# A change to a kernel

A Trainium2 kernel in raw Bass. Each change is traced through the code before it is run; then its result is given, and at the end why.

## The kernel

This version passes the check below. Parts that the changes do not touch are left out, as marked.

~~~python
from contextlib import ExitStack
import concourse.bass as bass
from concourse import mybir
ALU = mybir.AluOpType
ACT = mybir.ActivationFunctionType
F32 = mybir.dt.float32
F16 = mybir.dt.float16
BF16 = mybir.dt.bfloat16
I32 = mybir.dt.int32
U8 = mybir.dt.uint8
AX = mybir.AxisListType.X
P = 128
B, S, D, H, M = 2, 1024, 256, 16, 77
# ... lines 14 to 18 left out
CT = 4
R = CT * P
NCH = T // CT
CB = NCH // B
# ... lines 23 to 34 left out
COLS = ["L0_xattn_g_q", "L0_xattn_g_c", "L1_xattn_bq", "L1_xattn_bk", "L2_xattn_bq", "L2_xattn_bk",
        "L3_xattn_ln1_g", "L3_xattn_ln1_b", "L3_xattn_ln2_g", "L3_xattn_ln2_b", "L3_xattn_ln3_g", "L3_xattn_ln3_b"]
COL_B1 = len(COLS)
COL_FB1 = COL_B1 + F2 // D
NCOL = COL_FB1 + F3 // D
ROWS = ["L0_xattn_g_out", "L1_xattn_bv", "L2_xattn_bv", "L2_xattn_bo", "L2_xattn_b2",
        "L3_xattn_a1_bo", "L3_xattn_a2_bo", "L3_xattn_ff_b2"]
DELTAS = ["L3_xattn_d_q1", "L3_xattn_d_k1", "L3_xattn_d_v1", "L3_xattn_d_w1",
# ... lines 43 to 47 left out
def program(nc, a, out, scratch):
    with ExitStack() as ctx:
        def sb(name, shape, dt=F32):
            return ctx.enter_context(nc.sbuf_tensor(name, shape, dt))
        def ps(name, shape, dt=F32):
            return ctx.enter_context(nc.psum_tensor(name, shape, dt))
        def sem(name):
            return ctx.enter_context(nc.semaphore(name))
        X = sb("X", [P, T, D])
# ... lines 57 to 59 left out
        W = {n: spare[:, i * DC * D:(i + 1) * DC * D].rearrange("p (k n) -> p k n", k=DC) for i, n in enumerate(WEIGHTS[0:8])}
# ... lines 61 to 67 left out
        rows = {n: sb("row_" + n, [P, D]) for n in ROWS}
        delta = sb("delta", [P, 8])
# ... lines 70 to 73 left out
        vecs = sb("vecs", [NCOL, D])
        cols = sb("cols", [P, DC, NCOL])
# ... lines 76 to 81 left out
        keep_i = sb("keep_i", [T, P], I32)
        keep_r = sb("keep_r", [T, P])
        kmask_u = sb("kmask_u", [P, B, M], U8)
        kmask = sb("kmask", [P, B, M])
# ... lines 86 to 113 left out
        AT1 = sb("AT1", [P, DC, R])
        QT = sb("QT", [P, DC, R])
        GL = QT
        vt = QT[0:M, 0, :]
        def stage(u):
            return (QT[:], AT1[:], QTr[:].rearrange("p (k j) c q -> p k (j c q)", k=2))[u // 2][:, u % 2, :]
        E = sb("E", [P, 2, H * M])
        ET_space = sb("ET", [P, NG, G * P])
        ET = ET_space[0:M]
        ET16 = ET.rearrange("p g n -> p (g n)").bitcast(BF16)[:, 0:NG * G * P].rearrange("p (g n) -> p g n", g=NG)
        mx = sb("mx", [P, 2, H])
        mx3 = sb("mx3", [P, 2, H])
        sm = sb("sm", [P, 2, H])
        rec = sb("rec", [P, 2, H])
        on = sb("on", [P, D])
        OT = sb("OT", [P, DC, P])
        junk = XT[:, 0, :].rearrange("p (i d) -> p i d", i=2)
        ss = sb("ss", [P, T])
        ssz = sb("ssz", [P, T])
        bst = sb("bst", [P, 2, 6])
        mvt = sb("mvt", [P, 2, 2])
        mv = [sb(f"mv{i}", [P, T, 2]) for i in range(3)]
        ms = [sb(f"ms{i}", [P, T]) for i in range(5)]
        rstd = [sb(f"rstd{i}", [P, T]) for i in range(5)]
        et_all = ET_space[:].rearrange("p g n -> p (g n)")
        QM = et_all[:, 0:S].bitcast(BF16).rearrange("p (h q) -> p h q", h=H)
        PT = et_all[:, S:2 * S].bitcast(BF16).rearrange("p (i n) -> p i n", i=2)
        EX = spare.rearrange("p (i n) -> p i n", i=SAB)
        E4 = [E[:, 0, :], E[:, 1, :], spare[:, 0:H * M], spare[:, H * M:2 * H * M]]
        e_all = E[:].rearrange("p i n -> p (i n)")
        RN = e_all[:, 0:SAB * S // 2].bitcast(F16).rearrange("p (i n) -> p i n", i=SAB)
        nmx = sb("nmx", [P, 2])
        nms = sb("nms", [P, 2])
        rsum = sb("rsum", [P, SAB])
        rrec = sb("rrec", [P, SAB])
        rfac = sb("rfac", [P, SAB])
        SP = ps("SP", [P, NG, 512])
        TP = ps("TP", [P, 2, 512])
        MP = ps("MP", [P, 2, 512])
        TP16 = [TP[:, i, :].bitcast(F16) for i in range(2)]
        KV_BANKS = [MP, TP]
        WT_BANKS = [TP[:, 0, :], MP[:, 0, :], MP[:, 1, :]]
        block = ctx.enter_context(nc.Block())
        names = {}
        def sm_(name):
            if name not in names:
                names[name] = sem(name)
            return names[name]
        xrow = a["x"].rearrange("b s d -> (b s) d").rearrange("(t p) d -> p t d", p=P)
        orow = out.rearrange("b s d -> (b s) d").rearrange("(t p) d -> p t d", p=P)
        srow = scratch.rearrange("b m q -> b (m q)").rearrange("b (t p d) -> b p t d", p=P, d=D)
# ... lines 165 to 171 stand in the diff
                self.quant = i == 3
            SHARED = ("xn", "xtp", "xt", "qp", "q", "sp", "mx", "sub", "sum", "pr", "rn", "exp", "vc", "trp", "et", "pv", "ot")
            def s(self, name):
                return sm_(f"att_{name}" if name in self.SHARED else f"l{self.i}_{name}")
            def k(self, t):
                return self.i * T + t
        AHEAD = 2
        def row(x, t):
            if isinstance(t, int):
                return x[:, t, :]
            return x[:, bass.ds(t, 1), :].rearrange("p o d -> p (o d)")
        def one(x, t):
            return x[:, t:t + 1] if isinstance(t, int) else x[:, bass.ds(t, 1)]
        def tiles(eng, emit):
            for t in range(CT):
                emit(t, t)
            with eng.Fori(1, NCH - 1) as n:
                for r in range(CT):
                    emit(n * CT + r, r)
            for t in range(T - CT, T):
                emit(t, t % CT)
        def within(t, off):
            return not isinstance(t, int) or 0 <= t + off < T
        def neighbour(chain, c, t, r, off):
            if isinstance(t, int):
                c, u = c + (t + off) // T, (t + off) % T
                return (chain[c], u, u % CT) if 0 <= c < len(chain) else None
            return chain[c], t + off, (r + off) % CT
        L0 = Cross(0, W["L0_xattn_Wq"], W["L0_xattn_Wo"], None, KB[0])
        L1 = Cross(1, WT["L1_xattn_Wq"], None, None, KB[1])
        L2 = Cross(2, W["L2_xattn_Wq"], W["L2_xattn_Wo"], None, KB[0])
        L3 = Cross(3, W["L3_xattn_a2_wq"], W["L3_xattn_a2_wo"], None, KB3)
        CHAIN = [L0, L1, L2]
        @block.sync
        def _(sp):
# ... lines 207 to 222 stand in the diff
            sp.dma_start(W2, a["L2_xattn_W2"].rearrange("(k p) n -> p k n", p=P)).then_inc(s_in["w2"], 16)
            for n in WEIGHTS[13:]:
                sp.dma_start(W[n][:], a[n].rearrange("(k p) n -> p k n", p=P)).then_inc(s_in["w3"], 16)
            for c in range(NCH):
                b, h = c // CB, c % CB
                sp.wait_ge(L1.s("ot"), L1.k(CT * (c + 1)))
                sp.dma_start(scratch[b].rearrange("(k p) q -> p k q", p=P)[:, :, h * R:(h + 1) * R], AT1[:]).then_inc(sm_("at_out"), 16)
                if h == CB - 1:
                    sp.wait_ge(sm_("at_out"), 16 * (c + 1))
                    sp.dma_start(A2[:, b * TB:(b + 1) * TB, :], srow[b]).then_inc(sm_("a2_in"), 16)
            sp.wait_ge(sm_("m_yp"), T)
            sp.dma_start(FW1, a["L3_xattn_ff_w1"].rearrange("(k p) n -> p k n", p=P)).then_inc(s_in["wbig"], 16)
            for c in range(NCH):
                sp.wait_ge(sm_("f_x"), CT * (c + 1))
                sp.dma_start(orow[:, c * CT:(c + 1) * CT, :], X[:, c * CT:(c + 1) * CT, :]).then_inc(sm_("stored"), 16)
            sp.wait_ge(sm_("stored"), 16 * NCH)
        @block.gpsimd
        def _(pool):
            g = nc.gpsimd
            g.memset(ident[:], 0.0).then_inc(sm_("id0"), 1)
            g.memset(ident16[:], 0.0).then_inc(sm_("id0"), 1)
            g.memset(head_of[:], 1.0).then_inc(sm_("id0"), 1)
            pool.wait_ge(sm_("id0"), 3)
            for m in (ident, ident16):
                g.affine_select(out=m[:], in_=m[:], compare_op=ALU.not_equal, fill=1.0, base=0,
                                pattern=[[-1, P]], channel_multiplier=1).then_inc(sm_("ident"), 1)
            g.affine_select(out=head_of[:], in_=head_of[:], compare_op=ALU.is_ge, fill=0.0, base=0,
                            pattern=[[-HD, HH]], channel_multiplier=1).then_inc(sm_("ho"), 1)
            pool.wait_ge(sm_("ho"), 1)
            g.affine_select(out=head_of[:], in_=head_of[:], compare_op=ALU.is_ge, fill=0.0, base=HD - 1,
                            pattern=[[HD, HH]], channel_multiplier=-1).then_inc(sm_("ho"), 1)
            g.memset(cst[:, 0:T], -0.5).then_inc(sm_("cst"), 1)
            g.memset(cst[:, T:T + 1], ROUND).then_inc(sm_("cst"), 1)
            g.memset(ones16[:], 1.0).then_inc(sm_("cst"), 1)
            g.memset(VC[:], 0.0).then_inc(sm_("cst"), 1)
            g.memset(VC16[:], 0.0).then_inc(sm_("cst"), 1)
            pool.wait_ge(sm_("cst"), 5)
            pool.wait_ge(sm_("css"), B)
            g.tensor_scalar(crs[:], css[:], 1.0 / D, 1e-6, ALU.mult, ALU.add).then_inc(sm_("crs"), 1)
            pool.wait_ge(sm_("crs"), 1)
            g.tensor_tensor(crs[:], crs[:], cst[0:M, 0:B], ALU.pow).then_inc(sm_("crs"), 1)
            def powers(ready, count, i, src, mean, eps, t0=0, t1=T):
                pool.wait_ge(ready, count)
                g.tensor_scalar(ms[i][:, t0:t1], src[:, t0:t1], mean, eps, ALU.mult, ALU.add)
                g.drain()
                g.tensor_tensor(rstd[i][:, t0:t1], ms[i][:, t0:t1], cst[:, t0:t1], ALU.pow).then_inc(sm_("rstd"), 1)
            def probabilities(L, t, r):
                e = E4[r].rearrange("p (h m) -> p h m", h=H)
                pool.wait_ge(L.s("pr"), L.k(t) + 1)
                if L.quant and within(t, -2):
                    pool.wait_ge(L.s("trp"), (L.k(t) - 1) * NG)
                mm = g.tensor_tensor(e, e, rec[:, r % 2, :].unsqueeze(2).broadcast_to((P, H, M)), ALU.mult)
# ... lines 275 to 319 left out
        def _(pe):
            pe.wait_ge(sm_("ident"), 2)
            pe.wait_ge(s_in["small"], 16 * (len(COLS) + 2))
            for k in range(DC):
                pe.transpose(SP[:, 3, k * NCOL:(k + 1) * NCOL], vecs[:, k * P:(k + 1) * P], ident[0:NCOL, 0:NCOL])
            pe.wait_ge(s_in["ctx"], 16)
# ... lines 326 to 355 left out
            def other_layers():
                pe.wait_ge(s_in["kv"], 16 * 6)
                pe.wait_ge(s_in["wq1"], 16)
                pe.wait_ge(sm_("kt"), 2)
                pe.wait_ge(sm_("vv"), 1)
                for i, n in enumerate(("L1_xattn_Wq", "L1_xattn_Wk", "L1_xattn_Wv")):
# ... lines 362 to 377 left out
            pe.wait_ge(s_in["kv0"], 32)
            keys_and_values(0)
            pe.wait_ge(s_in["w0"], 32)
# ... lines 381 to 385 left out
            def query_projection(L, t, half):
                if L is L2 and half == 0 and isinstance(t, int) and t == 0:
                    pe.wait_ge(s_in["w2"], 64)
# ... lines 389 to 397 left out
            def scores(L, t, r, half):
# ... lines 399 to 414 left out
                if half:
                    mm.then_inc(L.s("sp"), 1)
            def heads_of(g):
                return [g // 2 * HH + 2 * q + g % 2 for q in range(G)]
            def e_transposes(L, t, r, g):
# ... lines 420 to 422 left out
                for q, h in enumerate(heads_of(g)):
# ... lines 424 to 426 left out
            def values(L, t, r, g):
# ... lines 428 to 432 left out
                for q, h in enumerate(heads_of(g)):
# ... lines 434 to 500 left out
            def chunks(emit):
                emit(0)
                with pe.Fori(1, NCH - 1) as n:
                    emit(n)
                emit(NCH - 1)
            cross(CHAIN)
            def mlp_chunk(n):
# ... lines 508 to 516 left out
                if not (isinstance(n, int) and n == NCH - 1):
# ... lines 518 to 522 left out
            pe.wait_ge(s_in["w3"], 16 * len(WEIGHTS[13:]))
            pe.wait_ge(sm_("m_x"), T)
            def qkv_chunk(n):
# ... lines 526 to 541 left out
                if not (isinstance(n, int) and n == NCH - 1):
# ... lines 543 to 545 left out
            pe.wait_ge(sm_("a_rd"), 6 * NCH)
            pe.wait_ge(sm_("a_q"), 6 * NCH)
# ... lines 548 to 581 left out
                pe.wait_ge(sm_("sa_ot"), t + 1)
                for k in range(DC):
                    mm = pe.matmul(MP[:, 1, 0:D], OT[:, k, :], W["L3_xattn_a1_wo"][:, k, :], start=k == 0, stop=k == DC - 1)
                mm.then_inc(sm_("sa_yp"), 1)
            def sa_tile(b, t, before):
                for h in range(H):
                    sa_scores(b, t, h)
                    if before is not None:
                        if h == 6:
                            sa_out_transposes(t - 1)
                        if h == 9:
                            sa_out_projection(t - 1)
                    if h >= 3:
                        sa_transposes(t, h - 3)
                    elif before is not None:
                        sa_transposes(t - 1, h - 3 + H)
                    if h >= 4:
                        sa_values(b, t, h - 4)
                    elif before is not None:
                        sa_values(before, t - 1, h - 4 + H)
            for b in range(B):
                sa_tile(b, b * TB, b - 1 if b else None)
                with pe.Fori(b * TB + 1, (b + 1) * TB) as t:
                    sa_tile(b, t, b)
            for h in range(H, H + 4):
                if h < H + 3:
                    sa_transposes(T - 1, h - 3)
                sa_values(B - 1, T - 1, h - 4)
            sa_out_transposes(T - 1)
            sa_out_projection(T - 1)
            pe.wait_ge(sm_("sa_x"), T)
            cross([L3])
            pe.wait_ge(s_in["wbig"], 16)
            def ff_chunk(n):
                pe.wait_ge(sm_("f_xt"), DC * (n + 1))
                if isinstance(n, int) and n == 0:
                    pe.wait_ge(L3.s("z"), T)
                for f in range(F2 // P):
                    for half in (1, 0):
                        if not isinstance(n, int) or n or f >= 2:
                            pe.wait_ge(sm_("f_h" if half == 0 else "f_g"), n * (F2 // P) + f - 1)
                        for k in range(DC):
                            mm = pe.matmul(SP[:, 2 * (f % 2) + half, :], FW1[:, k, half * F2 + f * P:half * F2 + (f + 1) * P], XT[:, k, :],
                                           start=k == 0, stop=k == DC - 1)
                        mm.then_inc(sm_("f_hp"), 1)
                if not (isinstance(n, int) and n == NCH - 1):
                    chunk_transposes(sm_("f_xn"), n + 2, sm_("f_xtp"))
                pe.wait_ge(sm_("f_h"), (n + 1) * (F2 // P))
                mlp_out(n, W["L3_xattn_ff_w2"], sm_("f_x"), sm_("f_yp"))
            chunk_transposes(sm_("f_xn"), 1, sm_("f_xtp"))
            chunks(ff_chunk)
# ... lines 633 to 648 stand in the diff
            act.wait_ge(sm_("cT_p"), 1)
            s.activation(cols[:].rearrange("p k n -> p (k n)"), SP[:, 3, 0:DC * NCOL], ACT.Copy).then_inc(sm_("cols"), 1)
            s.activation(cT[:].rearrange("p k n -> p (k n)"), MP[:, 0, 0:DC * B * M], ACT.Copy).then_inc(sm_("cT"), 1)
            act.wait_ge(sm_("cols"), 1)
            act.wait_ge(sm_("cT_p"), 2)
            for k in range(DC):
                s.activation(cnT[:, k, :], MP[:, 1, k * B * M:(k + 1) * B * M], ACT.Copy, scale=col("L0_xattn_g_c", k)).then_inc(sm_("cT"), 1)
            act.wait_ge(sm_("cst"), 5)
            def evacuate_keys(i):
                act.wait_ge(sm_("kt_p"), i + 1)
                for h in range(DC):
                    src = KV_BANKS[i % 2][:, 0, h * B * M:(h + 1) * B * M]
                    if i == 0:
                        mm = s.activation(KT[i][:, h, :], src, ACT.Copy)
                    elif i == 3:
                        mm = s.activation(KT[i][:, h, :], src, ACT.Identity, scale=inv[:, 5:6], bias=cst[:, T:T + 1])
                    else:
                        mm = s.activation(KT[i][:, h, :], src, ACT.Relu if i == 1 else ACT.Identity, bias=col(f"L{i}_xattn_bk", h))
                    mm.then_inc(sm_("kt"), 1)
            def square_input(t):
                if t >= 2:
                    act.wait_ge(sm_("ss"), t - 1)
                s.activation(junk[:, t % 2, :], X[:, t, :], ACT.Square, accum_out=ss[:, t:t + 1]).then_inc(sm_("ss"), 1)
            def other_layers():
# ... lines 673 to 679 stand in the diff
                evacuate_keys(2)
                act.wait_ge(sm_("inv"), 1)
                evacuate_keys(3)
                act.wait_ge(sm_("keep_p"), 1)
                s.activation(keep[:], MP[:, 0, 0:T], ACT.Copy).then_inc(sm_("keep"), 1)
            evacuate_keys(0)
            def evacuate_xt(ready, ready_n, done, scale=None, bias=None):
                act.wait_ge(ready, ready_n)
                for k in range(DC):
                    if scale is None:
                        mm = s.activation(XT[:, k, :], TP[:, k, :], ACT.Copy)
                    elif bias is None:
                        mm = s.activation(XT[:, k, :], TP[:, k, :], ACT.Copy, scale=col(scale, k))
                    else:
                        mm = s.activation(XT[:, k, :], TP[:, k, :], ACT.Identity, scale=col(scale, k), bias=col(bias, k))
                    mm.then_inc(done, 1)
            def evacuate_input(L, t):
                act.wait_ge(L.s("xtp"), L.k(t) + 1)
                for k in range(DC):
                    src = TP[:, 1, k * P:(k + 1) * P]
                    if L.i == 0:
                        mm = s.activation(XTt[:, k, :], src, ACT.Copy, scale=col("L0_xattn_g_q", k))
                    elif L.i == 3:
                        mm = s.activation(XTt[:, k, :], src, ACT.Identity, scale=col("L3_xattn_ln2_g", k), bias=col("L3_xattn_ln2_b", k))
                    elif k == 0:
                        mm = s.activation(XTt[:].rearrange("p k n -> p (k n)"), TP[:, 1, 0:DC * P], ACT.Copy)
                mm.then_inc(L.s("xt"), 1)
            def evacuate_queries(L, t, r):
                act.wait_ge(L.s("qp"), L.k(t) + 1)
                for h in range(DC):
                    src, dst = SP[:, 3, h * P:(h + 1) * P], QTr[:, r, h, :]
                    if L.i == 0:
                        if h == 0:
                            mm = s.activation(QTr[:, r], SP[:, 3, 0:DC * P].rearrange("p (k n) -> p k n", k=DC), ACT.Copy)
                    elif L.i == 3:
                        if h == 0:
                            mm = s.activation(QTr[:, r], SP[:, 3, 0:DC * P].rearrange("p (k n) -> p k n", k=DC), ACT.Identity,
                                              scale=inv[:, 4:5], bias=cst[:, T:T + 1])
                    else:
                        mm = s.activation(dst, src, ACT.Relu if L.i == 1 else ACT.Identity, bias=col(f"L{L.i}_xattn_bq", h))
                mm.then_inc(L.s("qe" if L.quant else "q"), 1)
            def evacuate_output(L, t, r):
                act.wait_ge(L.s("pv"), L.k(t) + 1)
                src = MP[:, 0, 0:DC * P].rearrange("p (k n) -> p k n", k=DC)
                if L.i != 1:
                    s.activation(OT[:], src, ACT.Copy, scale=out_scale[:, 1:2] if L.quant else 1.0).then_inc(L.s("ot"), 1)
                    return
                if r == 0 and within(t, -CT):
                    act.wait_ge(sm_("at_out"), t * (16 // CT))
                s.activation(AT1[:, :, r * P:(r + 1) * P], src, ACT.Copy).then_inc(L.s("ot"), 1)
            def exponentials(L, t, r):
                act.wait_ge(L.s("sub"), L.k(t) + 1)
                scale = one(keep, t) if L.i == 1 else {0: SCALE, 2: SCALE, 3: sim_scale[:, 1:2]}[L.i]
                s.activation(E4[r], E4[r], ACT.Exp, scale=scale).then_inc(L.s("exp"), 1)
            def square(t, r):
                if within(t, -2):
                    act.wait_ge(sm_("ssz"), t - 1)
                act.wait_ge(L0.s("z"), t + 1)
                s.activation(junk[:, r % 2, :], row(X, t), ACT.Square, accum_out=one(ssz, t)).then_inc(sm_("ssz"), 1)
            def cross(chain):
                for t in range(AHEAD + 1):
                    evacuate_input(chain[0], t)
                    evacuate_queries(chain[0], t, t)
                for t in range(AHEAD - 1):
                    exponentials(chain[0], t, t)
                if chain is CHAIN:
                    other_layers()
                def tile(c, t, r):
                    L = chain[c]
                    ahead, fresh, before, done = (neighbour(chain, c, t, r, off) for off in (AHEAD - 1, AHEAD + 1, -1, -2))
                    if ahead:
                        exponentials(*ahead)
                    if before:
                        evacuate_output(*before)
                    if fresh:
                        evacuate_input(*fresh[:2])
                    for g in range(NG):
                        act.wait_ge(L.s("trp"), L.k(t) * NG + g + 1)
                        if L.quant:
                            s.activation(ET16[:, g, :], TP16[g % 2][0:M, 0:G * P], ACT.Copy, bias=-HROUND).then_inc(L.s("et"), 1)
                        else:
                            s.activation(ET[:, g, :], TP[0:M, g % 2, :], ACT.Copy).then_inc(L.s("et"), 1)
                        if g == 2 and fresh:
                            evacuate_queries(*fresh)
                    if done and done[0] is L0:
                        square(*done[1:])
# ... lines 766 to 772 stand in the diff
            act.wait_ge(sm_("ssz"), T)
            def act_chunks(emit):
                emit(0)
                with act.Fori(1, NCH - 1) as n:
                    emit(n)
                emit(NCH - 1)
            def mlp_chunk(n):
                for f in range(F2 // P):
                    act.wait_ge(sm_("m_hp"), n * (F2 // P) + f + 1)
                    s.activation(hT[:, f, :], SP[:, f % 4, :], ACT.Gelu_apprx_tanh, bias=col(COL_B1 + f // DC, f % DC)).then_inc(sm_("m_h"), 1)
                if not (isinstance(n, int) and n == NCH - 1):
                    evacuate_xt(sm_("m_xtp"), n + 2, sm_("m_xt"))
            evacuate_xt(sm_("m_xtp"), 1, sm_("m_xt"))
            act_chunks(mlp_chunk)
            def qkv_chunk(n):
                for u in range(3 * DC):
                    act.wait_ge(sm_("a_p"), n * 6 + u + 1)
                    if not isinstance(n, int) or n:
                        act.wait_ge(sm_("a_q"), n * 6 + u - 5)
                    bank = SP[:, u, :] if u < 4 else MP[:, u - 4, :]
                    s.activation(stage(u), bank, ACT.Identity, scale=inv[:, u // DC:u // DC + 1], bias=cst[:, T:T + 1]).then_inc(sm_("a_rd"), 1)
                if not (isinstance(n, int) and n == NCH - 1):
                    evacuate_xt(sm_("a_xtp"), n + 2, sm_("a_xt"), "L3_xattn_ln1_g", "L3_xattn_ln1_b")
            evacuate_xt(sm_("a_xtp"), 1, sm_("a_xt"), "L3_xattn_ln1_g", "L3_xattn_ln1_b")
            act_chunks(qkv_chunk)
            def sa_exponentials(t, h):
                k = t * H + h
                act.wait_ge(sm_("sa_nms"), k + 1)
                if not (isinstance(t, int) and k < SAB):
                    act.wait_ge(sm_("sa_rn"), k - SAB + 1)
                s.activation(EX[:, h % SAB, :], SP[:, 2 * (h % 2):2 * (h % 2) + 2, :].rearrange("p a n -> p (a n)"), ACT.Exp,
                             bias=nms[:, h % 2:h % 2 + 1], scale=sim_scale[:, 0:1],
                             accum_out=rsum[:, h % SAB:h % SAB + 1]).then_inc(sm_("sa_exp"), 1)
            def sa_evacuate_output(t):
                act.wait_ge(sm_("sa_otp"), t + 1)
                s.activation(OT[:].rearrange("p k n -> p (k n)"), MP[:, 1, 0:DC * P], ACT.Copy).then_inc(sm_("sa_ot"), 1)
            for h in range(H):
                sa_exponentials(0, h)
            with act.Fori(1, T) as t:
                for h in range(H):
                    if h == 8:
                        sa_evacuate_output(t - 1)
                    sa_exponentials(t, h)
            sa_evacuate_output(T - 1)
            cross([L3])
            def ff_chunk(n):
                for f in range(F2 // P):
                    act.wait_ge(sm_("f_hp"), (n * (F2 // P) + f) * 2 + 1)
                    if not isinstance(n, int) or n or f >= 2:
                        act.wait_ge(sm_("f_h"), n * (F2 // P) + f - 1)
                    s.activation(GL[:, f % 2, :], SP[:, 2 * (f % 2) + 1, :], ACT.Gelu, bias=col(COL_FB1 + 4 + f // DC, f % DC)).then_inc(sm_("f_g"), 1)
                if not (isinstance(n, int) and n == NCH - 1):
# ... lines 825 to 828 left out
        def _(dve):
# ... lines 830 to 841 left out
            dve.wait_ge(s_in["kmask"], 16)
            link(v.tensor_copy(kmask[:], kmask_u[:]))
            link(v.tensor_reduce(anykey[:], kmask[:], AX, ALU.max))
            link(v.tensor_scalar(kbias[:], kmask[0:1].unsqueeze(2).broadcast_to((1, B, GS, M)), -1.0, -NEG, ALU.add, ALU.mult))
            def block_diagonal(i, dst, part=None):
                dve.wait_ge(sm_("kt"), DC * (i + 1))
                for b in range(B):
                    for k in range(DC):
                        if part not in (None, b * DC + k):
                            continue
                        mm = v.tensor_tensor(dst[:, b, k], KT[i][:, k, b * M:(b + 1) * M].unsqueeze(1).broadcast_to((P, HH, M)),
                                             head_of[:].unsqueeze(2).broadcast_to((P, HH, M)), ALU.mult)
# ... lines 854 to 857 left out
            def context_values(i):
                dve.wait_ge(sm_("vv_p"), i + 1)
                src = KV_BANKS[i % 2][0:M, 1, :].rearrange("p (b d) -> p b d", b=B)
                if i < 3:
# ... lines 862 to 867 left out
                    for b in range(B):
                        mm = v.tensor_tensor(dst[:, b], src[:, b], rows[f"L{i}_xattn_bv"][0:M], ALU.add)
# ... lines 870 to 876 left out
            def other_layers():
                dve.wait_ge(s_in["mask"], 16 * (len(DELTAS) + 1 + len(ROWS)))
                link(v.reciprocal(inv[:], delta[:]))
# ... lines 880 to 882 left out
                link(v.tensor_tensor(tmp2[:], delta[:, 0:8:4], delta[:, 1:8:4], ALU.mult))
                link(v.tensor_scalar(sim_scale[:], tmp2[:], SCALE, None, ALU.mult))
                link(v.tensor_tensor(out_scale[:], delta[:, 2:8:4], delta[:, 3:8:4], ALU.mult))
                link(v.tensor_copy(keep_r[:], keep_i[:]))
# ... lines 887 to 899 left out
            def max_and_shift(L, t, r):
                dve.wait_ge(L.s("sp"), L.k(t) + 1)
# ... lines 902 to 907 left out
                for (src, dst), d in zip(split(E4[r]), ms_):
                    mm = v.tensor_tensor(dst, src, d.unsqueeze(d.ndim).broadcast_to(tuple(dst.shape)), ALU.subtract)
# ... lines 910 to 921 left out
            def residual(L, t):
                dve.wait_ge(L.s("yp"), t + 1)
                v.tensor_tensor(row(X, t), MP[:, 1, 0:D], row(X, t), ALU.add).then_inc(L.s("z"), 1)
            def head_sums(L, t, r):
                e = E4[r].rearrange("p (h m) -> p h m", h=H)
                dve.wait_ge(L.s("exp"), L.k(t) + 1)
                v.tensor_reduce(sm[:, r % 2, :], e, AX, ALU.add).then_inc(L.s("sum"), 1)
                dve.wait_ge(L.s("sum"), L.k(t) + 1)
                if not L.quant:
                    if L.i or within(t, -2):
                        dve.wait_ge(L.s("rn"), L.k(t) - 1)
                    v.reciprocal(rec[:, r % 2, :], sm[:, r % 2, :]).then_inc(L.s("pr"), 1)
                    return
                v.reciprocal(mx3[:, r % 2, :], sm[:, r % 2, :]).then_inc(L.s("rec3"), 1)
                dve.wait_ge(L.s("rec3"), t + 1)
                dve.wait_ge(L.s("rn"), L.k(t) - 1)
                v.tensor_scalar(rec[:, r % 2, :], mx3[:, r % 2, :], inv[:, 7:8], None, ALU.mult).then_inc(L.s("pr"), 1)
            def clip_probabilities(t, r):
                dve.wait_ge(L3.s("rn"), L3.k(t) + 1)
                v.tensor_scalar(E16[:, r % 2, :], E16[:, r % 2, :], HROUND + 255.0, None, ALU.min).then_inc(L3.s("clip"), 1)
            def query_input(L, t, r):
                x = row(X, t)
                if within(t, -CT):
                    dve.wait_ge(L.s("xtp"), L.k(t) - CT + 1)
                if L.i == 0:
                    v.tensor_scalar(xn[:, r, :], x, one(rstd[0], t), None, ALU.mult).then_inc(L.s("xn"), 1)
                elif L.i == 1:
                    v.scalar_tensor_tensor(out=xn[:, r, :], in0=x, scalar=one(rstd[1], t), in1=rows["L0_xattn_g_out"][:],
                                           op0=ALU.mult, op1=ALU.mult).then_inc(L.s("xn"), 1)
                    v.drain()
                    v.tensor_copy(x, xn[:, r, :]).then_inc(sm_("x1"), 1)
                elif L.i == 2:
                    v.tensor_tensor(xn[:, r, :], row(A2, t), x, ALU.add).then_inc(L.s("xn"), 1)
                    dve.wait_ge(L.s("xn"), L.k(t) + 1)
                    v.tensor_tensor(x, xn[:, r, :], rows["L2_xattn_bo"][:], ALU.add)
                else:
                    v.tensor_scalar(xn[:, r, :], x, one(mv[1][:, :, 0], t), one(rstd[3], t), ALU.subtract, ALU.mult).then_inc(L.s("xnn"), 1)
                    dve.wait_ge(L.s("xnn"), t + 1)
                    v.tensor_tensor(x, x, rows["L3_xattn_a2_bo"][:], ALU.add).then_inc(L.s("xn"), 1)
            def quantise_queries(t, r):
                dve.wait_ge(L3.s("qe"), t + 1)
                v.tensor_scalar(QTr[:, r], QTr[:, r], -ROUND, -128.0, ALU.add, ALU.max).then_inc(L3.s("qc"), 1)
                dve.wait_ge(L3.s("qc"), t + 1)
                v.tensor_scalar(QT2[:, r], QTr[:, r], 127.0, None, ALU.min).then_inc(L3.s("q"), 1)
            def statistics(t, r, i):
                v.drain()
                v.bn_stats(bst[:, r % 2, :], row(X, t))
                v.drain()
                v.bn_aggr(mvt[:, r % 2, :], bst[:, r % 2, :])
                v.drain()
                v.tensor_copy(row(mv[i], t), mvt[:, r % 2, :]).then_inc(sm_(f"mv{i}"), 1)
# ... lines 973 to 978 stand in the diff
                            dve.wait_ge(sm_("rstd"), 3)
                        if not isinstance(t, int) and r == 0:
                            dve.wait_ge(sm_("rstd"), 4)
                    if L is L2:
                        if isinstance(t, int) and t == 0:
                            dve.wait_ge(sm_("a2_in"), 16)
                            dve.wait_ge(sm_("x1"), T)
                        if not isinstance(t, int) and r == 0:
                            dve.wait_ge(sm_("a2_in"), 16 * B)
                    query_input(L, t, r)
                first = chain[0]
                for t in range(AHEAD + 2):
                    inputs(first, t, t % CT)
                if first.quant:
                    for t in range(AHEAD + 1):
                        quantise_queries(t, t)
                for t in range(AHEAD):
                    max_and_shift(first, t, t)
                if chain is CHAIN:
                    other_layers()
                chunk_values(first, 0)
                head_sums(first, 0, 0)
                def finish(L, t, r):
                    if L.wo is not None:
                        residual(L, t)
                    if L.quant:
                        statistics(t, r, 2)
                def tile(c, t, r):
                    L = chain[c]
                    done, after, ahead, fresh, new = (neighbour(chain, c, t, r, off) for off in (-2, 1, AHEAD, AHEAD + 1, AHEAD + 2))
                    if r == 0 and (c or within(t, -1)):
                        chunk_values(L, t)
                    if done:
                        finish(*done)
                    if new:
                        inputs(*new)
                    if L.quant:
                        clip_probabilities(t, r)
                    if ahead:
                        max_and_shift(*ahead)
                    if after:
                        head_sums(*after)
                    if L.quant and fresh:
                        quantise_queries(*fresh[1:])
                    if isinstance(t, int) and L is L0 and t < CT:
                        block_diagonal(1, KB[1], r)
                    if isinstance(t, int) and L is L0 and t >= CT:
                        block_diagonal(3, KB3, r)
                    if isinstance(t, int) and L is L1 and t < CT:
                        block_diagonal(2, KB[0], r)
                for c in range(len(chain)):
                    tiles(dve, lambda t, r, c=c: tile(c, t, r))
                finish(chain[-1], T - 2, CT - 2)
                finish(chain[-1], T - 1, CT - 1)
            def dve_chunks(emit):
                emit(0)
                with dve.Fori(1, NCH - 1) as n:
                    emit(n)
# ... lines 1037 to 1043 stand in the diff
                if not isinstance(n, int) or n:
                    dve.wait_ge(sm_("m_xtp"), n)
                v.tensor_copy(xn[:], chunk_of(X, n)).then_inc(sm_("m_xn"), 1)
                dve.wait_ge(sm_("m_xn"), n + 1)
                v.tensor_tensor(chunk_of(X, n), xn[:], rows["L2_xattn_b2"][:].unsqueeze(1).broadcast_to((P, CT, D)), ALU.add).then_inc(sm_("m_xb"), 1)
            def mlp_chunk(n):
                dve.wait_ge(sm_("m_xb"), n + 1)
                if not (isinstance(n, int) and n == NCH - 1):
                    mlp_input(n + 1)
                for j in range(CT):
                    t = n * CT + j
                    dve.wait_ge(sm_("m_yp"), t + 1)
                    v.tensor_tensor(row(X, t), MP[:, j % 2, 0:D], row(X, t), ALU.add).then_inc(sm_("m_x"), 1)
                    statistics(t, j, 0)
            dve.wait_ge(L2.s("z"), T)
            mlp_input(0)
            dve_chunks(mlp_chunk)
            def qkv_input(n):
                if not isinstance(n, int) or n:
                    dve.wait_ge(sm_("a_xtp"), n)
                for j in range(CT):
                    t = n * CT + j
                    mm = v.tensor_scalar(xn[:, j, :], row(X, t), one(mv[0][:, :, 0], t), one(rstd[2], t), ALU.subtract, ALU.mult)
                mm.then_inc(sm_("a_xn"), 1)
            def qkv_chunk(n):
                if not (isinstance(n, int) and n == NCH - 1):
                    qkv_input(n + 1)
                for u in range(3 * DC):
                    i, h = u // DC, u % DC
                    dve.wait_ge(sm_("a_rd"), n * 6 + u + 1)
                    st = stage(u)
                    if i < 2:
                        dst = (QT1, KT1)[i][:, h, n * R:(n + 1) * R] if isinstance(n, int) else (QT1, KT1)[i][:, h, bass.ds(n * R, R)]
                    else:
                        t = n * CT + 2 * h
                        dst = (V1[:, t:t + 2, :] if isinstance(t, int) else V1[:, bass.ds(t, 2), :]).rearrange("p t d -> p (t d)")
                    v.tensor_scalar(st, st, -ROUND, -128.0, ALU.add, ALU.max).then_inc(sm_("a_cl"), 1)
                    dve.wait_ge(sm_("a_cl"), n * 6 + u + 1)
                    v.tensor_scalar(dst, st, 127.0, None, ALU.min).then_inc(sm_("a_q"), 1)
            dve.wait_ge(sm_("m_x"), T)
            dve.wait_ge(sm_("mv0"), T)
            dve.wait_ge(sm_("rstd"), 5)
            qkv_input(0)
            dve_chunks(qkv_chunk)
            dve.wait_ge(sm_("a_q"), 6 * NCH)
            def sa_mask(t, half):
                v.tensor_tensor(QM[:, half * HH:(half + 1) * HH, :],
                                QT1[:, half, bass.ds(t * P, P)].unsqueeze(1).broadcast_to((P, HH, P)),
                                head_of16[:].unsqueeze(2).broadcast_to((P, HH, P)), ALU.mult).then_inc(sm_("sa_qm"), 1)
            def sa_max(t, h):
                dve.wait_ge(sm_("sa_sp"), t * H + h + 1)
                v.tensor_reduce(nmx[:, h % 2:h % 2 + 1], SP[:, 2 * (h % 2):2 * (h % 2) + 2, :].rearrange("p a n -> p (a n)"), AX,
# ... lines 1096 to 1110 left out
            def sa_bias(t):
                v.tensor_tensor(row(X, t), row(X, t), rows["L3_xattn_a1_bo"][:], ALU.add).then_inc(sm_("sa_b"), 1)
            def sa_residual(t):
                dve.wait_ge(sm_("sa_yp"), t + 1)
                dve.wait_ge(sm_("sa_b"), t + 1)
                v.tensor_tensor(row(X, t), MP[:, 1, 0:D], row(X, t), ALU.add).then_inc(sm_("sa_x"), 1)
# ... lines 1117 to 1158 left out
            def ff_input(n):
                if not isinstance(n, int) or n:
                    dve.wait_ge(sm_("f_xtp"), n)
                for j in range(CT):
                    t = n * CT + j
                    mm = v.tensor_scalar(xn[:, j, :], row(X, t), one(mv[2][:, :, 0], t), one(rstd[4], t), ALU.subtract, ALU.mult)
                mm.then_inc(sm_("f_xn"), 1)
                dve.wait_ge(sm_("f_xn"), n + 1)
                v.tensor_tensor(chunk_of(X, n), chunk_of(X, n), rows["L3_xattn_ff_b2"][:].unsqueeze(1).broadcast_to((P, CT, D)), ALU.add).then_inc(sm_("f_xb"), 1)
            def ff_chunk(n):
                for f in range(F2 // P):
                    dve.wait_ge(sm_("f_hp"), (n * (F2 // P) + f) * 2 + 2)
                    dve.wait_ge(sm_("f_g"), n * (F2 // P) + f + 1)
                    v.scalar_tensor_tensor(out=hT[:, f, :], in0=SP[:, 2 * (f % 2), :], scalar=col(COL_FB1 + f // DC, f % DC), in1=GL[:, f % 2, :],
                                           op0=ALU.add, op1=ALU.mult).then_inc(sm_("f_h"), 1)
                    if f == 1 and not (isinstance(n, int) and n == NCH - 1):
                        ff_input(n + 1)
                dve.wait_ge(sm_("f_xb"), n + 1)
                for j in range(CT):
                    t = n * CT + j
                    dve.wait_ge(sm_("f_yp"), t + 1)
                    v.tensor_tensor(row(X, t), MP[:, j % 2, 0:D], row(X, t), ALU.add).then_inc(sm_("f_x"), 1)
# ... lines 1181 to 1202 left out
~~~

## The check

Each version is built for the chip and then run in the instruction-level simulator with its race detector on. The run must end, and the outputs must be finite and agree with the reference within bounds. A version can fail by a data race, a semaphore race, a deadlock, NaN or inf, wrong values, a read of memory that it has not written, or a refusal by the build. The simulator fills memory that was never written with NaN and refuses most reads of bytes that still belong to an earlier tile. The race detector takes semaphore waits and drains, with what follows from them, as order. Queue order serves between TensorE's matmuls and transposes, except in the row-tile case below; on another engine it does not order a compute instruction's write after an earlier compute instruction's read, whatever the distance. It also counts as data races, when nothing orders them, two engines on one PSUM bank and 32-partition quadrant, reads included; two matmuls from different row tiles of one tiling mode into one bank and quadrant; and two Pool instructions in which different Q7 cores both read or both write the same 16 partitions, the cores being counted from each operand's start partition. A wait on an engine's compute instruction covers its earlier compute instructions. Most reads of SBUF or PSUM bytes last written under another tensor's name are refused, padding included.

## Change 1, to the kernel above

~~~diff
--- before.py
+++ after.py
@@ -165,7 +165,7 @@
         def col(name, k):
             c = COLS.index(name) if isinstance(name, str) else name
             return cols[:, k, c:c + 1]
-        s_in = {n: sm_("in_" + n) for n in ("ctx", "small", "kmask", "kv0", "kv", "wq1", "w0", "x", "w2", "wbig", "w3", "mask")}
+        s_in = {n: sm_("in_" + n) for n in ("ctx", "small", "kmask", "kv0", "kv", "wq1", "w0", "x", "x_rest", "w2", "wbig", "w3", "mask")}
         class Cross:
             def __init__(self, i, wq, wo, qcol, kb):
                 self.i, self.wq, self.wo, self.kb = i, wq, wo, kb
@@ -207,16 +207,26 @@
             sp.dma_start(cx[:], a["ctx_1024"].rearrange("b m d -> m b d")).then_inc(s_in["ctx"], 16)
             def load(n, group):
                 sp.dma_start(W[n][:], a[n].rearrange("(k p) n -> p k n", p=P)).then_inc(s_in[group], 16)
+            for i, n in enumerate(COLS):
+                sp.dma_start(vecs[i:i + 1, :], a[n].rearrange("(o d) -> o d", o=1)).then_inc(s_in["small"], 16)
+            sp.dma_start(vecs[COL_B1:COL_FB1, :], a["L2_xattn_b1"].rearrange("(o d) -> o d", d=D)).then_inc(s_in["small"], 16)
+            sp.dma_start(vecs[COL_FB1:NCOL, :], a["L3_xattn_ff_b1"].rearrange("(o d) -> o d", d=D)).then_inc(s_in["small"], 16)
+            sp.dma_start(kmask_u[:], a["mask_BxS2_bf1"].rearrange("(o b) m -> o b m", o=1).broadcast_to((P, B, M))).then_inc(s_in["kmask"], 16)
             for n in WEIGHTS[0:2]:
                 load(n, "kv0")
             for c in range(NCH):
-                sp.dma_start(X[:, c * CT:(c + 1) * CT, :], xrow[:, c * CT:(c + 1) * CT, :]).then_inc(s_in["x"], 16)
-                if c == 0:
+                sp.dma_start(X[:, c * CT:(c + 1) * CT, :], xrow[:, c * CT:(c + 1) * CT, :]).then_inc(s_in["x" if c < CB else "x_rest"], 16)
+                if c == CB - 1:
                     for n in ("L0_xattn_Wq", "L0_xattn_Wo"):
                         load(n, "w0")
             load("L1_xattn_Wq", "wq1")
             for n in WEIGHTS[2:8]:
                 load(n, "kv")
+            for i, n in enumerate(DELTAS):
+                sp.dma_start(delta[:, i:i + 1], a[n].rearrange("(o d) -> o d", o=1).broadcast_to((P, 1))).then_inc(s_in["mask"], 16)
+            sp.dma_start(keep_i[:], a["mask_BxS_ik0"].rearrange("b s -> (b s)").rearrange("(t p) -> t p", p=P)).then_inc(s_in["mask"], 16)
+            for n in ROWS:
+                sp.dma_start(rows[n][:], a[n].rearrange("(o d) -> o d", o=1).broadcast_to((P, D))).then_inc(s_in["mask"], 16)
             for n in ("L2_xattn_Wq", "L2_xattn_Wo"):
                 sp.dma_start(W[n][:], a[n].rearrange("(k p) n -> p k n", p=P)).then_inc(s_in["w2"], 16)
             sp.dma_start(W1, a["L2_xattn_W1"].rearrange("(k p) n -> p k n", p=P)).then_inc(s_in["w2"], 16)
@@ -633,16 +643,6 @@
         @block.scalar
         def _(act):
             s = nc.scalar
-            for i, n in enumerate(COLS):
-                act.dma_start(vecs[i:i + 1, :], a[n].rearrange("(o d) -> o d", o=1)).then_inc(s_in["small"], 16)
-            act.dma_start(vecs[COL_B1:COL_FB1, :], a["L2_xattn_b1"].rearrange("(o d) -> o d", d=D)).then_inc(s_in["small"], 16)
-            act.dma_start(vecs[COL_FB1:NCOL, :], a["L3_xattn_ff_b1"].rearrange("(o d) -> o d", d=D)).then_inc(s_in["small"], 16)
-            act.dma_start(kmask_u[:], a["mask_BxS2_bf1"].rearrange("(o b) m -> o b m", o=1).broadcast_to((P, B, M))).then_inc(s_in["kmask"], 16)
-            for i, n in enumerate(DELTAS):
-                act.dma_start(delta[:, i:i + 1], a[n].rearrange("(o d) -> o d", o=1).broadcast_to((P, 1))).then_inc(s_in["mask"], 16)
-            act.dma_start(keep_i[:], a["mask_BxS_ik0"].rearrange("b s -> (b s)").rearrange("(t p) -> t p", p=P)).then_inc(s_in["mask"], 16)
-            for n in ROWS:
-                act.dma_start(rows[n][:], a[n].rearrange("(o d) -> o d", o=1).broadcast_to((P, D))).then_inc(s_in["mask"], 16)
             act.wait_ge(s_in["ctx"], 16)
             for b in range(B):
                 s.activation(cn[:, b, :], cx[:, b, :], ACT.Square, accum_out=css[:, b:b + 1]).then_inc(sm_("css"), 1)
@@ -673,7 +673,7 @@
                 for i, dst in enumerate((WT["L1_xattn_Wq"], W["L1_xattn_Wk"], W["L1_xattn_Wv"])):
                     act.wait_ge(sm_("wt_p"), i + 1)
                     s.activation(dst[:].rearrange("p k n -> p (k n)"), WT_BANKS[i], ACT.Copy).then_inc(sm_("wt"), 1)
-                act.wait_ge(s_in["x"], 16 * NCH)
+                act.wait_ge(s_in["x_rest"], 16 * (NCH - CB))
                 for t in range(TB, T):
                     square_input(t)
                 evacuate_keys(1)
@@ -766,7 +766,7 @@
                 for c in range(len(chain)):
                     tiles(act, lambda t, r, c=c: tile(c, t, r))
                 evacuate_output(chain[-1], T - 1, CT - 1)
-            act.wait_ge(s_in["x"], 16 * NCH)
+            act.wait_ge(s_in["x"], 16 * CB)
             for t in range(TB):
                 square_input(t)
             cross(CHAIN)
@@ -973,6 +973,7 @@
             def cross(chain):
                 def inputs(L, t, r):
                     if L is L0 and not isinstance(t, int) and r == 0:
+                        dve.wait_ge(s_in["x_rest"], 16 * (NCH - CB))
                         dve.wait_ge(sm_("rstd"), 2)
                     if L is L1:
                         if isinstance(t, int) and t == 0:
@@ -1037,7 +1038,7 @@
                 emit(NCH - 1)
             def chunk_of(x, n):
                 return x[:, n * CT:(n + 1) * CT, :] if isinstance(n, int) else x[:, bass.ds(n * CT, CT), :]
-            dve.wait_ge(s_in["x"], 16 * NCH)
+            dve.wait_ge(s_in["x"], 16 * CB)
             dve.wait_ge(sm_("rstd"), 1)
             cross(CHAIN)
             def mlp_input(n):
~~~

### Trace

1. Hunks in order.
- `s_in` gains `"x_rest"`, one more named semaphore, `in_x_rest`.
- The sync stream takes over the loads of `vecs` (14 DMAs on `small`), `kmask_u` (one on `kmask`), `delta`, `keep_i` and `rows` (on `mask`).
- The four `X` chunk loads split between `x` and `x_rest`. The two `w0` loads move from after chunk 0 to after chunk 1.
- The scalar stream loses the same small loads.
- Scalar `other_layers` waits on `x_rest` instead of all of `x`.
- Before `square_input(0..TB-1)`, the scalar stream waits on `x` at `16 * CB`.
- DVE `inputs` gets a wait on `x_rest` in the loop case with `r == 0`.
- The DVE wait before `cross(CHAIN)` drops to `16 * CB`.

2. Constants. The lines that define T and TB are left out. The layout `"(t p) d -> p t d"` over B*S = 2048 rows with P = 128 gives T = 16. `NCH = T // CT` = 4 and `CB = NCH // B` = 2. `A2[:, b * TB:(b + 1) * TB, :]` filled once per batch gives TB = 8. Chunk c covers tiles 4c to 4c+3.

3. Increments on the split semaphores. c = 0 and 1 satisfy `c < CB`, so `in_x` ends at 32. c = 2 and 3 bring `in_x_rest` to 32. The waits ask for `16 * CB` = 32 and `16 * (NCH - CB)` = 32, the full totals. The Trainium skill, on DMA semaphores, warns that two DMAs in flight on one semaphore can fill a partial count for each other. Could that let a wait through early? Not here, because 32 is reached only when all engine increments of both DMAs have arrived. Tiles 0..7 are therefore landed at `x` 32, and tiles 8..15 at `x_rest` 32.

4. Does any printed wait still ask for 64 on `x`? The two scalar waits and the DVE wait were the ones with `16 * NCH`, and all three are changed. Parts of the Pool and PE streams are left out, so an unseen wait cannot be excluded. The printed Pool helper `powers` waits on the `ready` it is handed, and nothing shows it reading `s_in["x"]`.

5. Scalar reads of `X`. After `in_x` >= 32, `for t in range(TB): square_input(t)` reads tiles 0..7, exactly chunks 0 and 1. `cross(CHAIN)` then runs `other_layers`, where `x_rest` >= 32 stands in front of `for t in range(TB, T)`, tiles 8..15. The middle trip t = 8 also waits `ss` >= 7 for `junk` slot 0, and the wait covers t = 6. The later reads in `square(t, r)` wait on `L0.s("z")` >= t + 1, which comes after the DVE residual of that tile.

6. DVE reads of `X` before `x_rest`. After `in_x` >= 32, `for t in range(AHEAD + 2)` takes tiles 0..3. In `tiles`, integer t = 0..3 gives `new` at offset 4, hence tiles 4..7. `neighbour` keeps these as Python integers, so the new wait is skipped, and all of them lie in chunk 1. Does a tile in chunk 2 slip through as an integer? Integer t = 4..11 never occurs, because the Fori covers n = 1 and 2.

7. DVE in the loop. At n = 1, r = 0, t = 4 is symbolic and `new` is (L0, t + 4, (0 + 4) % 4 = 0), tile 8. The call `inputs` meets `not isinstance(t, int) and r == 0` and waits `x_rest` >= 32 and `rstd` >= 2 before `query_input` reads `row(X, t)`. r = 1, 2, 3 follow on the same instruction stream, after that wait, with tiles 9..11. n = 2 takes tiles 12..15 with the wait already met. Integer t = 12..15 then has `new` in L1. The loop covers exactly the late half.

8. Could some other DVE operation touch tiles 8..15 earlier? `finish` uses offset -2. In the first loop trip it works on tiles 2..5. Its residual on tile 8 comes at t = 10, after the wait in the n = 1 trip. In that trip `finish(*done)` at r = 0 precedes the wait, but it touches tile 2. DVE writes to `X` therefore follow the DMA writes of the same bytes.

9. Deadlock question on `x_rest`. The sync stream issues all four X loads before its first wait in the printed lines, `L1.s("ot")`. Nothing on DVE or scalar has to advance for them to start, so both waits are met in time.

10. Moved small loads. `small` receives len(COLS) = 12 plus 2, that is 14 DMAs and 224, matching `pe.wait_ge(s_in["small"], 16 * (len(COLS) + 2))`. `kmask` gets 16, and DVE waits for 16. `mask` gets `len(DELTAS) + 1 + len(ROWS)` DMAs, the same factor as in the DVE wait. Each group has a single issuer, as before. No copy of a load remains on scalar, so no total is exceeded.

11. Did the scalar stream get an order from issuing these loads itself? Issuing a DMA gives no completion. Its uses go through produced values: `cols` after `cT_p` and its own `sm_("cols")` wait, `inv` after `sm_("inv")`, and `keep` after `keep_p`. `vecs` is read by PE after the full `small`. DVE reads `delta`, `keep_i` and `rows` in and after `other_layers`, behind the full `mask`. Its earlier `inputs` calls are for L0, whose branch uses only `rstd[0]`.

12. Moved loads and storage. `vecs`, `keep_i`, `kmask_u`, `delta` and `rows` are separate `sb` allocations. The moved DMAs write them once, with no earlier user. They are plain copies with equal dtypes, legal on the sync HWDGE queue. The largest is a broadcast of D floats to 128 partitions, nowhere near 65,535 descriptors per engine.

13. `w0` and the spare overlay. `w0` still gets 32, and PE waits 32. `E4[2]` and `E4[3]` share bytes with weights 0..4 in `spare`. Did the old full-`x` wait protect them? It never covered `kv`. DVE first writes `E4[2]` in `max_and_shift` for tile 2, after its `other_layers`. PE waits `kv` 96 before using those weights. The deciding DVE lines 887 to 899 are left out, and that order is untouched by the change.

14. Semaphore supply. One name is added to a set of roughly a hundred against the 256 on the core, of which some are reserved, and no SBUF or PSUM is added.

15. Weighing. No fault follows from the printed lines. The riskiest new access is the DVE read of X tile 8 at n = 1. It is closed by `dve.wait_ge(s_in["x_rest"], 16 * (NCH - CB))` ahead of `query_input`, while integer tiles stop at 7. The residual risk is a left-out wait or reader on the old `x` total. The forecast is a pass.

Verdict before the run: it passes the check (chance of passing: 93 in 100).

### Result

The version passed the check.

## Why change 1 passed

A near version failed with a semaphore race:

~~~text
SemaphoreRace: Activation (I-6311) waits for semaphore $107 in_x >= 32, which can be met by SP (I-70) (incremented it to 16), SP (I-71) (incremented it to 32) and also by SP (I-74) (incremented it to 48), SP (I-75) (incremented it to 64): on hardware the wait may pass after either.
~~~

From that version to this one:

~~~diff
--- before.py
+++ after.py
@@ -166,5 +166,5 @@
             c = COLS.index(name) if isinstance(name, str) else name
             return cols[:, k, c:c + 1]
-        s_in = {n: sm_("in_" + n) for n in ("ctx", "small", "kmask", "kv0", "kv", "wq1", "w0", "x", "w2", "wbig", "w3", "mask")}
+        s_in = {n: sm_("in_" + n) for n in ("ctx", "small", "kmask", "kv0", "kv", "wq1", "w0", "x", "x_rest", "w2", "wbig", "w3", "mask")}
         class Cross:
             def __init__(self, i, wq, wo, qcol, kb):
@@ -216,5 +216,5 @@
                 load(n, "kv0")
             for c in range(NCH):
-                sp.dma_start(X[:, c * CT:(c + 1) * CT, :], xrow[:, c * CT:(c + 1) * CT, :]).then_inc(s_in["x"], 16)
+                sp.dma_start(X[:, c * CT:(c + 1) * CT, :], xrow[:, c * CT:(c + 1) * CT, :]).then_inc(s_in["x" if c < CB else "x_rest"], 16)
                 if c == CB - 1:
                     for n in ("L0_xattn_Wq", "L0_xattn_Wo"):
@@ -674,5 +674,5 @@
                     act.wait_ge(sm_("wt_p"), i + 1)
                     s.activation(dst[:].rearrange("p k n -> p (k n)"), WT_BANKS[i], ACT.Copy).then_inc(sm_("wt"), 1)
-                act.wait_ge(s_in["x"], 16 * NCH)
+                act.wait_ge(s_in["x_rest"], 16 * (NCH - CB))
                 for t in range(TB, T):
                     square_input(t)
@@ -974,5 +974,5 @@
                 def inputs(L, t, r):
                     if L is L0 and not isinstance(t, int) and r == 0:
-                        dve.wait_ge(s_in["x"], 16 * NCH)
+                        dve.wait_ge(s_in["x_rest"], 16 * (NCH - CB))
                         dve.wait_ge(sm_("rstd"), 2)
                     if L is L1:
~~~

The risk is waiting for half of `X`. The sync stream issues all four chunk loads with no printed wait between them, so chunks 2 and 3 can be in flight beside 0 and 1. This version gives them separate counters: `s_in["x" if c < CB else "x_rest"]`. `in_x` then totals 32 and `act.wait_ge(s_in["x"], 16 * CB)` asks for 32; `in_x_rest` also totals 32, with matching waits. Each wait needs every increment of its semaphore.

The near version put all four loads on `x`, total 64. Its message names an Activation wait for `in_x >= 32` that SP (I-70) and (I-71) can meet, and also (I-74) and (I-75). That is the wait before `square_input(t)` for tiles 0..7: it is the only printed Activation wait on `in_x` that asks for 32. The Trainium skill's DMA page gives the same rule: with two DMAs in flight on one semaphore, engine completions of the later can fill the count of the earlier. On a chip tiles 0..7 could be read stale (not run).

Readers of the late half stay covered. On scalar, `x_rest` stands before tiles 8..15. On DVE it is met at n = 1, r = 0, before tile 8; the integer calls before it reach only tile 7.

The trace in hindsight. The forecast was right. Step 3 decided it: 32 is the full total on each semaphore, so no other DMA can supply it. Steps 5 to 8 place the readers correctly. One side remark in step 13 is inexact: of weights 0..4, the first two are loaded on `kv0`, and PE waits `kv0` 32 before `keys_and_values(0)`; `kv` 96 counts only the loads of weights 2..7. The change leaves both waits as they were, so the forecast does not depend on it. The values for T and TB in step 2 are inferred from printed shapes. Step 13 leaves lines 887 to 899 open, and the semaphore count in step 14 is an estimate. The equal dtypes in step 12 rest on inputs not printed. The pass settles, for the checker, the doubt in steps 4 and 15 about an unseen wait for the old `x` total, the `spare` overlay and the semaphore supply.

To carry over. When a wait on a group of DMA loads is lowered to part of the group, check whether later loads in flight increment the same semaphore. If they do, and their increments are ordered neither after the wait nor after the increments it counts, the partial count proves nothing, and the later part needs such an order or its own semaphore, with each late reader moved to it.
